# A change to a kernel

A Trainium2 kernel in raw Bass. Each change is traced through the code before it is run; then its result is given, and at the end why.

## The inputs

From the reference program:

~~~python
kernel_name = 'mk_seq_preln_d1_jaxref_r4_7b5705'
_drawn_inputs = setup_inputs
def setup_inputs(seed: int=0):
    np.random.seed(seed)
    _w = jnp.asarray
    def _L0_attn_setup():
        import jax, jax.numpy as jnp
        import numpy as np
        D_MODEL = 512
        N_HEADS = 32
        N_KV_HEADS = 8
        D_K = D_MODEL // N_HEADS
        REPS = N_HEADS // N_KV_HEADS
        B, S = (2, 512)
        key = jax.random.key(seed)
        ks = jax.random.split(key, 6)
        sd = 1.0 / np.sqrt(D_MODEL)
        return {'x': jax.random.normal(ks[0], (B, S, D_MODEL), jnp.float32), 'Wq': jax.random.normal(ks[1], (D_MODEL, N_HEADS * D_K), jnp.float32) * sd, 'bq': jnp.zeros((N_HEADS * D_K,), jnp.float32), 'Wk': jax.random.normal(ks[2], (D_MODEL, N_KV_HEADS * D_K), jnp.float32) * sd, 'bk': jnp.zeros((N_KV_HEADS * D_K,), jnp.float32), 'Wv': jax.random.normal(ks[3], (D_MODEL, N_KV_HEADS * D_K), jnp.float32) * sd, 'bv': jnp.zeros((N_KV_HEADS * D_K,), jnp.float32), 'Wo': jax.random.normal(ks[4], (N_HEADS * D_K, D_MODEL), jnp.float32) * sd, 'bo': jnp.zeros((D_MODEL,), jnp.float32)}
    _L0_attn_in = _L0_attn_setup()
    def _L0_ffn_setup():
        import jax, jax.numpy as jnp
        import numpy as np
        NUM_EXPERTS_PER_TOK = 2
        key = jax.random.key(seed)
        k1, k2, k3, k4 = jax.random.split(key, 4)
        B, S, D, O, E = (4, 512, 512, 512, 8)
        x = jax.random.normal(k1, (B, S, D), dtype=jnp.float32)
        gate_w = jax.random.normal(k2, (E, D), dtype=jnp.float32) * (1.0 / np.sqrt(D))
        expert_w = jax.random.normal(k3, (E, O, D), dtype=jnp.float32) * (1.0 / np.sqrt(D))
        expert_b = jax.random.normal(k4, (E, O), dtype=jnp.float32) * 0.01
        return {'x': x, 'gate_w': gate_w, 'expert_w': expert_w, 'expert_b': expert_b}
    _L0_ffn_in = _L0_ffn_setup()
    _d = {'L0_attn_x': _L0_attn_in['x'], 'L0_attn_Wq': _L0_attn_in['Wq'], 'L0_attn_bq': _L0_attn_in['bq'], 'L0_attn_Wk': _L0_attn_in['Wk'], 'L0_attn_bk': _L0_attn_in['bk'], 'L0_attn_Wv': _L0_attn_in['Wv'], 'L0_attn_bv': _L0_attn_in['bv'], 'L0_attn_Wo': _L0_attn_in['Wo'], 'L0_attn_bo': _L0_attn_in['bo'], 'L0_ffn_gate_w': _L0_ffn_in['gate_w'], 'L0_ffn_expert_w': _L0_ffn_in['expert_w'], 'L0_ffn_expert_b': _L0_ffn_in['expert_b']}
    _x0 = _d['L0_attn_x']
    _d['L0_attn_x'] = jax.random.normal(jax.random.fold_in(jax.random.key(seed), 1), (1, 2048, 512), dtype=_x0.dtype)
    del _x0
    return _d
def setup_inputs(seed=0):
    import zlib
    import numpy as np
    out = dict(_drawn_inputs(seed))
    spreads = {'L0_attn_bq': (0.0, 0.312),
     'L0_attn_bk': (0.0, 0.8),
     'L0_attn_bv': (0.0, 0.1),
     'L0_attn_bo': (0.0, 0.1)}
    factors = {'L0_ffn_expert_b': 8.0}
    for name, (base, spread) in spreads.items():
        noise = np.random.default_rng([zlib.crc32(name.encode()), seed]).standard_normal(out[name].shape)
        drawn = base * np.exp(spread * noise) if base else spread * noise
        out[name] = jnp.asarray(drawn.astype(out[name].dtype))
    for name, factor in factors.items():
        out[name] = (out[name] * factor).astype(out[name].dtype)
    return out
~~~

## The kernel

This version passes the check below. Parts that the changes do not touch are left out, as marked.

~~~python
from contextlib import ExitStack
import concourse.bass as bass
from concourse import mybir
ALU = mybir.AluOpType
ACT = mybir.ActivationFunctionType
AX = mybir.AxisListType
F32 = mybir.dt.float32
BF16 = mybir.dt.bfloat16
U32 = mybir.dt.uint32
F32R = mybir.dt.float32r
P = 128
EPS = 1e-5
def preln_attention_moe(nc, x, Wq, bq, Wk, bk, Wv, bv, Wo, bo, gate_w, expert_w, expert_b, out):
    _, T, D = x.shape
    E = gate_w.shape[1]
    KVD = Wk.shape[1]
    DK = 16
    G = KVD // DK
    REP = D // KVD
    KD = D // P
    CH = 512
    NC = T // CH
    TT = CH // P
    NKT = T // P
    NKC = T // CH
    N = G * NC
# ... lines 27 to 30 left out
    CROW = NTERM * DK
    SROW = CROW + 3
    SLOTS = 8
    LEAD = 2
    PRING = 16
# ... lines 36 to 42 left out
    NS = 2 * T // P + E - 1
    SR = 4
    slots_x = nc.dram_tensor("slots_x", [NS * P, D], F32).ap()
    slots_y = nc.dram_tensor("slots_y", [NS * P, D], F32).ap()
    q_parts = nc.dram_tensor("q_parts", [3, D, T], BF16).ap()
    k_parts = nc.dram_tensor("k_parts", [3, KVD, T], BF16).ap()
    heads_out = nc.dram_tensor("heads_out", [NC, P, TT, G + 1, REP * DK], F32).ap()
    x_t = x.rearrange("a (n p) d -> p (a n) d", p=P)
    out_t = out.rearrange("a (n p) d -> p (a n) d", p=P)
    with ExitStack() as ctx:
        def sb(name, shape, dt=F32):
            return ctx.enter_context(nc.sbuf_tensor(name, shape, dt))
        def sem(name):
            return ctx.enter_context(nc.semaphore(name))
# ... lines 57 to 64 stand in the diff
        bk_sb = sb("bk_sb", [P, 1])
        bo_sb = sb("bo_sb", [P, D])
        ones = sb("ones", [P, P])
        before = sb("before", [P, P])
# ... lines 69 to 72 left out
        slot_no = sb("slot_no", [1, NS, E])
# ... lines 74 to 77 left out
        mv2 = sb("mv2", [P, NKT, 2])
        std2 = sb("std2", [P, NKT])
        rstd2 = sb("rstd2", [P, NKT])
        eps_sb = sb("eps_sb", [P, 1])
# ... lines 82 to 95 left out
        def in_turn(*turns):
            made = []
            for turn in turns:
                with ExitStack() as stack:
                    made.append([stack.enter_context(nc.sbuf_tensor(name, shape, dt)) for name, shape, dt in turn])
            return made
        with nc.sbuf_tensor("we_raw", [P, E, KD, D], F32) as we_raw:
            pass
        we_lo = sb("we_lo", [P, E, KD, D], F32R)
        ((wo_raw, wo_hi), (wo_lo,), (xn2, logits, logits2, pick, first, second, chosen, top, g_exp, totals, counts,
# ... lines 106 to 108 left out
            [("xn2", [P, SR, D], F32),
# ... lines 110 to 123 left out
             ("expert_cmp", [1, NS, E], F32),
             ("expert_f", [1, NS], F32)])
        xs = sb("xs", [P, SR, D])
        ys = sb("ys", [P, SR, D])
        (arena_q, arena_k, arena_p, v_all), = in_turn(
            [("arena_q", [P, 8192], F32),
             ("arena_k", [P, 8192], F32),
# ... lines 131 to 139 stand in the diff
        qf = arena_k[:, 1792:4352].rearrange("p (u s) -> p u s", u=5)
        parts = arena_k[:, 4352:8192].bitcast(BF16).rearrange("p (u a s) -> p u a s", u=5, a=3)
        xn = arena_p[:, 0:2048].rearrange("p (n d) -> p n d", d=D)
        xT = arena_p[:, 2048:4096].rearrange("p (k s) -> p k s", k=KD)
        wq_sb = arena_p[:, 4096:6144].rearrange("p (k n) -> p k n", k=KD)
        wk_sb = arena_p[:, 6144:6656].rearrange("p (k n) -> p k n", k=KD)
        wv_sb = arena_p[:, 6656:7168].rearrange("p (k n) -> p k n", k=KD)
        bv_sb = arena_p[:, 7168:7680].rearrange("p (t n) -> p t n", t=TT)
        q_st = arena_q[:, :].bitcast(BF16).rearrange("p (c h s) -> p c h s", c=SLOTS, h=REP)
# ... lines 149 to 151 left out
        probs = arena_p[:, :].rearrange("p (r s) -> p r s", r=PRING)
        x_dma = [sem(f"x_dma{c}") for c in range(NC)]
# ... lines 154 to 179 left out
        pv_done = sem("pv_done")
# ... lines 181 to 193 left out
        onorm_ready = sem("onorm_ready")
        o_dma = sem("o_dma")
        at_dma = sem("at_dma")
        xr_dma = sem("xr_dma")
        xb_ready = sem("xb_ready")
        wo_split = sem("wo_split")
        we_split = sem("we_split")
        wlo_ready = sem("wlo_ready")
        elo_ready = sem("elo_ready")
        at_full = sem("at_full")
        at_hi = sem("at_hi")
        at_evac = sem("at_evac")
        wo_full = sem("wo_full")
        x2_ready = sem("x2_ready")
# ... lines 208 to 213 stand in the diff
        xt_evac = sem("xt_evac")
        gl_full = sem("gl_full")
        step_g = sem("step_g")
        gd_ready = sem("gd_ready")
# ... lines 218 to 230 left out
        bias_done = sem("bias_done")
        xs_dma = [sem(f"xs_dma{b}") for b in range(SR)]
        y_full = sem("y_full")
        y_evac = sem("y_evac")
# ... lines 235 to 237 left out
        sum2 = sem("sum2")
        out_dma = sem("out_dma")
        sp_passed = sem("sp_passed")
        dve_passed = sem("dve_passed")
        def ring_bank(entry):
            return SBANKS[RING.index(entry) % len(SBANKS)]
        B_OUT, B_MAX = ring_bank(("outputs", 0)), ring_bank(("maxima", 0))
        block = ctx.enter_context(nc.Block())
        @block.gpsimd
        def _(pool):
            pool.memset(ident[:, :], 0.0).then_inc(pool_step, 1)
# ... lines 249 to 269 left out
            pool.dma_start(wg_sb[:, :, :], gate_w.rearrange("(k p) n -> p k n", p=P)).then_inc(wc_dma, 16)
# ... lines 271 to 274 left out
            pool.wait_ge(zero_dma, 16 * NS)
# ... lines 276 to 282 left out
            pool.wait_ge(parts_stored, 1 + 16 * 5 * NC)
# ... lines 284 to 286 left out
            pool.wait_ge(v_evac, 1 + NC)
            with pool.Fori(0, G) as g:
                pool.wait_ge(pv_done, PRING // REP + NKT * NC * g)
                pool.tensor_copy(v_cur[:, :, 0:DK], v_all[:, :, bass.ds(g * DK, DK)]).then_inc(v_ready, 1)
            pool.wait_ge(wc_dma, 16 * (4 + E))
            pool.wait_ge(s_full, UNITS * N)
            for c in range(NC):
                pool.dma_start(x2_all[:, c * TT:(c + 1) * TT, :], x_t[:, c * TT:(c + 1) * TT, :]).then_inc(xr_dma, 16)
                pool.wait_ge(xr_dma, 16 * (c + 1))
                for t in range(TT):
                    tile = x2_all[:, c * TT + t, :]
# ... lines 298 to 310 stand in the diff
                    pool.indirect_dma_start(buf[:, n % SR, :], None, slots_y,
                                            bass.IndirectOffsetOnAxis(ap=slot_i[:, a, n:n + 1],
                                                                      axis=0)).then_inc(yt_dma[n % SR], 16)
        @block.sync
        def _(sp):
            for c in range(NC):
                if c == 1:
                    sp.wait_ge(x_dma[0], 16)
                    sp.sem_inc(x_ready, 1)
                sp.dma_start(x_all[:, c * TT:(c + 1) * TT, :], x_t[:, c * TT:(c + 1) * TT, :]).then_inc(x_dma[c], 16)
            for c in range(1, NC):
                sp.wait_ge(x_dma[c], 16)
                sp.sem_inc(x_ready, 1)
            def wait_first(s, value):
                sp.wait_ge(s, value)
                sp.sem_inc(sp_passed, 1)
            def store_parts(c, u):
                wait_first(parts_ready, 5 * c + u + 1)
                dst = k_parts if u == 0 else q_parts[:, (u - 1) * P:u * P, :]
# ... lines 330 to 334 left out
            def load_keys(groups, done):
                for t in range(NTERM):
                    src = k_parts[K_PART[t]].rearrange("(g d) s -> d g s", d=DK)
                    sp.dma_start(k_st[t * DK:(t + 1) * DK, groups, :], src[:, groups, :]).then_inc(done, 16)
            def load_queries(j):
                g, qc, slot = j // NC, j % NC, j % SLOTS
                for t in range(NTERM):
                    src = q_parts[Q_PART[t]].rearrange("(f d) s -> d f s", d=DK)
                    sp.dma_start(q_st[t * DK:(t + 1) * DK, bass.ds(slot, 1), :, :].squeeze(1),
                                 src[:, bass.ds(g * REP, REP), bass.ds(qc * CH, CH)]).then_inc(q_dma, 16)
                wait_first(q_dma, 16 * NTERM * (j + 1))
            def place_shift(j):
                wait_first(shift_ready, j + 1)
                for a in range(3):
                    dst = q_st[CROW + a:CROW + a + 1, bass.ds(j % SLOTS, 1), :, :].squeeze(1)
# ... lines 350 to 352 left out
            def store_heads(i):
                wait_first(onorm_ready, 1 + i + 1)
                slot = i + NC - 1
                dst = heads_out[bass.ds(slot % NC, 1)].squeeze(0)
                sp.dma_start(dst[:, :, bass.ds(slot // NC, 1), :].squeeze(2),
                             o_norm[:, :, :, :].rearrange("p t h d -> p t (h d)")).then_inc(o_dma, 16)
            store_parts(NC - 1, 0)
            sp.wait_ge(parts_stored, 1 + 16 * (5 * (NC - 1) + 1))
# ... lines 361 to 365 left out
            sp.wait_ge(parts_stored, 1 + 16 * 5 * NC)
# ... lines 367 to 375 left out
            with sp.Fori(N - SLOTS, N - 2) as i:
                store_heads(i)
                place_shift(i + 1)
            def load_heads(c):
                src = heads_out[bass.ds(c, 1)].squeeze(0)
                sp.dma_start(at[:, bass.ds((c + 1) % 2, 1), :, :].squeeze(1),
                             src[:, :, 1:G + 1, :].rearrange("p t g f -> p t (g f)")).then_inc(at_dma, 16)
            sp.wait_ge(o_dma, 1 + 16 * (N - 2))
            sp.wait_ge(v_ready, G)
# ... lines 385 to 395 stand in the diff
                load_heads(c)
            def load_slots(s, b):
                sp.dma_start(xs[:, b, :], slots_x[bass.ds(s * P, P), :]).then_inc(xs_dma[b], 16)
            def store_slots(s, b):
                wait_first(y_evac, SR + s + 1)
                sp.dma_start(slots_y[bass.ds(s * P, P), :], ys[:, b, :]).then_inc(ys_dma[b], 16)
            for b in range(SR):
                sp.wait_ge(sc_dma[b], 32 * (NKT // SR))
            for b in range(SR):
# ... lines 405 to 416 stand in the diff
                wait_first(sum2, SR + n + 1)
                sp.dma_start(out_t[:, bass.ds(n, 1), :], x2_all[:, bass.ds(n, 1), :]).then_inc(out_dma, 16)
            sp.wait_ge(out_dma, 16 * NKT)
        @block.scalar
        def _(act):
            for s, n in ((t_evac, 2), (proj_evac, 5), (p_ready, 3)):
                act.sem_inc(s, n)
# ... lines 424 to 431 left out
            def evacuate_transposes(n, dst, t):
                act.wait_ge(t_full, n + 1)
                act.activation(dst[:, :, t * P:(t + 1) * P],
                               bank[:, 6 + t % 2, :].rearrange("p (k s) -> p k s", k=KD),
                               ACT.Copy).then_inc(t_evac, 1)
            def deviation(c):
                act.wait_ge(mv_ready, c + 1)
                act.activation(std[:, :], mv[:, :, 1], ACT.Sqrt, bias=eps_sb[:, 0:1]).then_inc(std_ready, 1)
            def project_chunk(c, last):
# ... lines 441 to 443 left out
                if not last:
                    deviation(c + 1)
                act.wait_ge(parts_stored, 1 + 16 * 5 * c)
                for u in range(5):
                    act.wait_ge(proj_full, 5 * c + u + 1)
                    bias = bk_sb[:, 0:1] if u == 0 else bq_sb[:, u - 1:u]
                    act.activation(qf[:, u, :], bank[:, u, :], ACT.Identity, bias=bias).then_inc(proj_evac, 1)
                    act.wait_ge(proj_evac, 5 + 5 * c + u + 1)
                    act.activation(parts[:, u, 0, :], qf[:, u, :], ACT.Copy).then_inc(hi_ready, 1)
            deviation(0)
            with act.Fori(0, NC - 1) as c:
                project_chunk(c, False)
# ... lines 456 to 462 stand in the diff
                act.activation(o_acc[:, :], bank[:, 6, :], ACT.Copy).then_inc(o_ready, 1)
            with act.Fori(0, N) as i:
                for u in range(UNITS):
# ... lines 466 to 468 left out
                    if u % REP == 0:
                        act.wait_ge(pv_done, NKT * i + u // REP + 1)
                    act.activation(probs[:, u % PRING, :], bank[:, ring_bank(("score", u)), :],
                                   ACT.Exp, scale=SCALE).then_inc(p_ready, 1)
# ... lines 473 to 496 stand in the diff
            def output_evac(s, b):
# ... lines 498 to 517 stand in the diff
            for s in range(NS // SR * SR, NS):
                slot_step(s, s % SR)
        @block.tensor
        def _(pe):
            pe.wait_ge(ident_ready, 1)
            pe.wait_ge(consts, 4)
            def transpose_tile(n, src, ready, t):
                pe.wait_ge(ready, n[0])
                pe.wait_ge(t_evac, n[1])
                for k in range(KD):
                    mm = pe.transpose(bank[:, 6 + t % 2, k * P:(k + 1) * P], src[:, t, k * P:(k + 1) * P], ident[:, :])
                mm.then_inc(t_full, 1)
            with pe.Fori(0, NC) as c:
# ... lines 531 to 534 left out
                for u in range(5):
                    pe.wait_ge(proj_evac, 5 * c + u + 1)
                    for k in range(KD):
                        w = wk_sb[:, k, :] if u == 0 else wq_sb[:, k, (u - 1) * P:u * P]
                        mm = pe.matmul(bank[:, u, :], w, xT[:, k, :], start=(k == 0), stop=(k == KD - 1))
                    mm.then_inc(proj_full, 1)
                pe.wait_ge(v_evac, c + 1)
                for t in range(TT):
                    for k in range(KD):
                        mm = pe.matmul(bank[:, 5, t * KVD:(t + 1) * KVD], xT[:, k, t * P:(t + 1) * P],
                                       wv_sb[:, k, :], start=(k == 0), stop=(k == KD - 1))
                mm.then_inc(v_full, 1)
            def max_unit(j, m):
                h, qt, half = m // (2 * TT), m // 2 % TT, m % 2
                pe.wait_ge(m_done, MUNITS * j + m + 1)
                qo = (j % SLOTS) * (REP * CH) + h * CH + qt * P
                for q in range(2):
                    mm = pe.matmul(bank[:, 2 + 2 * (m % 2) + q, :], q_flat[0:CROW, bass.ds(qo, P)],
                                   k_flat[0:CROW, bass.ds((j // NC) * T + (2 * half + q) * CH, CH)],
                                   start=True, stop=True)
                mm.then_inc(m_full, 1)
            def max_transpose(j):
                pe.wait_ge(maxq_ready, j + 1)
                pe.transpose(bank[0:REP * TT, B_MAX, 0:P], max_q[:, :], ident[:, :]).then_inc(mT_full, 1)
            def ring_bank_free(i, entry):
# ... lines 560 to 565 left out
                elif kind == "outputs":
                    pe.wait_ge(onorm_ready, 2 + i)
                else:
                    pe.wait_ge(neg_ready, min(i, N - 2) + 3 if isinstance(i, int) else i + 3)
            def score_unit(i, u):
# ... lines 571 to 573 left out
                pe.matmul(bank[:, ring_bank(("score", u)), :], k_flat[0:SROW, bass.ds((i // NC) * T + kt * P, P)],
                          q_flat[0:SROW, bass.ds(qo, CH)], start=True, stop=True).then_inc(s_full, 1)
            def value_product(i, kt):
                pe.wait_ge(p_ready, len(SBANKS) + UNITS * i + REP * (kt + 1))
                for h in range(REP):
                    mm = pe.matmul(bank[32 * h:32 * h + 32, 6, :], v_cur[:, kt, :],
                                   probs[:, (REP * kt + h) % PRING, :],
                                   start=(kt == 0), stop=(kt == NKT - 1))
                mm.then_inc(pv_done, 1)
            def output_transpose(i):
                pe.wait_ge(o_ready, i + 1)
                if isinstance(i, int) and i == N:
                    pe.wait_ge(p_ready, len(SBANKS) + UNITS * N)
                else:
                    ring_bank_free(i, ("outputs", 0))
                for t in range(TT):
                    mm = pe.transpose(bank[:, B_OUT, t * P:(t + 1) * P], o_acc[:, t * P:(t + 1) * P], ident[:, :])
                mm.then_inc(oT_full, 1)
            pe.wait_ge(proj_evac, 5 + 5 * NC)
            pe.wait_ge(v_evac, 1 + NC)
# ... lines 594 to 603 left out
            def attention_step(i, kt, with_max, with_shift):
# ... lines 605 to 609 left out
                if kt >= 1:
                    if kt == 1:
                        pe.wait_ge(v_ready, i // NC + 1)
# ... lines 613 to 636 left out
            other_steps(N - LEAD - 1, True, True)
            for i in range(N - LEAD, N):
                first_step(i, False)
                other_steps(i, False, i < N - 1)
            value_product(N - 1, NKT - 1)
            output_transpose(N)
            def product(out_, lhs, rhs, first=True, last=True):
                terms = [(lhs[0], rhs[0]), (lhs[1], rhs[0]), (lhs[0], rhs[1])]
                for q, (a, w) in enumerate(terms):
                    for k in range(KD):
                        mm = pe.matmul(out_, a(k), w(k), start=(q == 0 and k == 0), stop=(q == 2 and k == KD - 1))
                return mm
# ... lines 649 to 676 stand in the diff
                    mm = pe.transpose(bank[:, 5 + b, k * P:(k + 1) * P], src[:, k * P:(k + 1) * P], ident[:, :])
# ... lines 678 to 695 stand in the diff
            pe.wait_ge(tot_ready, 1)
            pe.matmul(bank[:, 4, 0:P + E], before[:, :], chosen[:, :, :].rearrange("p n e -> p (n e)"),
                      start=True, stop=False)
            pe.matmul(bank[:, 4, 0:P + E], totals[:, :], before_tile[:, :, :].rearrange("p n e -> p (n e)"),
                      start=False, stop=True).then_inc(rank_full, 1)
            with pe.Fori(0, NKT // 2) as m:
                for b in range(2):
                    n = 2 * m + b
                    pe.wait_ge(gw_ready, n + 1)
                    pe.transpose(bank[:, 7, b * P:(b + 1) * P], g_pad[:, b, :], ident[:, :]).then_inc(gT_full, 1)
                    pe.wait_ge(gT_evac, n + 1)
                    pe.wait_ge(bias_done, n + 1)
# ... lines 708 to 719 stand in the diff
                         lambda k: we_lo[:, bass.ds(expert, 1), k, :].squeeze(1)]).then_inc(y_full, 1)
            pe.wait_ge(elo_ready, E)
            pe.wait_ge(expert_ready, 1)
            pe.wait_ge(bias_done, 2 + NKT)
            transpose_slots(0, 0)
            with pe.Fori(0, NS // SR) as m:
                for b in range(SR):
                    slot_step(m * SR + b, b)
            for s in range(NS // SR * SR, NS):
                slot_step(s, s % SR)
        @block.vector
# ... lines 731 to 737 stand in the diff
            dve.memset(v_cur[:, :, DK:2 * DK], 1.0).then_inc(consts, 1)
            dve.memset(g_pad[:, :, :], 0.0).then_inc(consts, 1)
            dve.memset(be_sb[:, :], 0.0).then_inc(consts, 1)
            dve.wait_ge(ident_ready, 1)
            dve.reduce_sum(gates[:, 0, :], ident[:, :].rearrange("p (n e) -> p e n", e=E), AX.X).then_inc(consts, 1)
            dve.wait_ge(consts, 5)
            dve.tensor_copy(before_tile[:, :, :], gates[:, 0:1, :].to_broadcast([P, NKT + 1, E])).then_inc(eye_ready, 1)
            def chain(s, base):
                n = [0]
                def link(ins):
# ... lines 748 to 750 left out
                    dve.sem_inc(dve_passed, 1)
                return link
            STEPS_N, STEPS_S = TT * 2 + 1, 5 * 2
            def normalise_chunk(c):
# ... lines 755 to 760 left out
                dve.sem_inc(mv_ready, 1)
# ... lines 762 to 765 left out
                for t in range(TT):
                    dve.tensor_scalar(xn[:, t, :], x_all[:, bass.ds(c * TT + t, 1), :].squeeze(1), mv[:, t, 0:1],
                                      rstd[:, t:t + 1], ALU.subtract, ALU.mult).then_inc(xn_ready, 1)
            def split_chunk(c):
                link = chain(step_s, STEPS_S * c)
                for u in range(5):
                    dve.wait_ge(hi_ready, 5 * c + u + 1)
                    link(dve.tensor_tensor(qf[:, u, :], qf[:, u, :], parts[:, u, 0, :], ALU.subtract))
                    link(dve.tensor_copy(parts[:, u, 1, :], qf[:, u, :]))
                    dve.tensor_tensor(parts[:, u, 2, :], qf[:, u, :], parts[:, u, 1, :],
                                      ALU.subtract).then_inc(parts_ready, 1)
                dve.wait_ge(v_full, c + 1)
                dve.tensor_tensor(v_all[:, bass.ds(c * TT, TT), :], bank[:, 5, :].rearrange("p (t n) -> p t n", t=TT),
                                  bv_sb[:, :, :], ALU.add).then_inc(v_evac, 1)
            normalise_chunk(0)
            with dve.Fori(0, NC - 1) as c:
# ... lines 782 to 790 stand in the diff
                               AX.X).then_inc(m_done, 1)
            def combine_max(j):
                dve.wait_ge(m_done, 2 + MUNITS * (j + 1))
                dve.reduce_max(max_q[:, :], max_kc[:, :].rearrange("p (r c) -> p r c", c=2),
                               AX.X).then_inc(maxq_ready, 1)
            def make_shift(j, part):
                base = 3 * j
                if part == 0:
                    dve.wait_ge(mT_full, j + 1)
                    dve.wait_ge(shift_dma, 1 + 48 * j)
                    dve.tensor_scalar(negmax[:, :], bank[0:REP * TT, B_MAX, 0:P], -1.0, None,
                                      ALU.mult).then_inc(neg_ready, 1)
# ... lines 803 to 805 left out
                elif part == 2:
                    dve.wait_ge(step_m, base + 1)
                    dve.tensor_tensor(negmax[:, :], negmax[:, :], shift[:, 0, :], ALU.subtract).then_inc(step_m, 1)
# ... lines 809 to 811 left out
                else:
                    dve.wait_ge(step_m, base + 3)
                    dve.tensor_tensor(shift[:, 2, :], negmax[:, :], shift[:, 1, :],
                                      ALU.subtract).then_inc(shift_ready, 1)
            def normalise(i):
                dve.wait_ge(oT_full, i + 1)
                dve.wait_ge(o_dma, 1 + 16 * i)
                o = bank[:, B_OUT, :].rearrange("p (t h f) -> p t h f", t=TT, h=REP)
                dve.reciprocal(o_rec[:, :, :, :], o[:, :, :, DK:DK + 1]).then_inc(rec_ready, 1)
                dve.wait_ge(rec_ready, i + 1)
                dve.tensor_tensor(o_norm[:, :, :, :], o[:, :, :, 0:DK], o_rec[:, :, :, :].to_broadcast([P, TT, REP, DK]),
                                  ALU.mult).then_inc(onorm_ready, 1)
# ... lines 824 to 843 left out
                    dve.wait_ge(maxq_ready, i + LEAD + 1)
            with dve.Fori(0, N - LEAD) as i:
                round_(i, True, True)
# ... lines 847 to 862 stand in the diff
                    dve.sem_inc(dve_passed, 1)
# ... lines 864 to 881 stand in the diff
                dve.tensor_copy(mv2[:, bass.ds(c * TT, TT), :], mv[:, :, :]).then_inc(step_c, 1)
# ... lines 883 to 894 stand in the diff
                                  ALU.subtract, ALU.mult).then_inc(xn2_ready, 1)
            def transposed_lo(q, b):
# ... lines 897 to 911 stand in the diff
            link(dve.memset(chosen[:, NKT:NKT + 1, :], 0.0))
            link(dve.tensor_copy(logits[:, :, :], bank[:, 7, 0:NKT * E].rearrange("p (n e) -> p n e", e=E)))
            def choose(src, a, mask):
                link(dve.reduce_max(top[:, 2 * a, :, :].squeeze(2), src[:, :, :], AX.X))
                link(dve.tensor_tensor(pick[:, :, :], src[:, :, :], top[:, 2 * a, :, :].to_broadcast(tok), ALU.is_equal))
                link(dve.tensor_tensor(pick[:, :, :], pick[:, :, :], rev[:, :, :], ALU.mult))
                link(dve.reduce_max(top[:, 2 * a + 1, :, :].squeeze(2), pick[:, :, :], AX.X))
# ... lines 919 to 921 left out
            link(dve.scalar_tensor_tensor(logits2[:, :, :], first[:, :, :], -3e38, logits[:, :, :], ALU.mult, ALU.add))
            choose(logits2, 1, second)
            dve.tensor_tensor(chosen[:, 0:NKT, :], first[:, :, :], second[:, :, :], ALU.add).then_inc(chosen_ready, 1)
            dve.tensor_tensor(g_exp[:, 0, :, :], top[:, 2, :, :], top[:, 0, :, :], ALU.subtract).then_inc(gd_ready, 1)
            dve.wait_ge(tot_full, 1)
            dve.tensor_copy(totals[:, :], bank[:, 4, 256:256 + P]).then_inc(tot_ready, 1)
# ... lines 928 to 952 left out
            link(dve.tensor_tensor(first[:, :, :], first[:, :, :], g_w[:, 0, :, :].to_broadcast(tok), ALU.mult))
            link(dve.tensor_tensor(second[:, :, :], second[:, :, :], g_w[:, 1, :, :].to_broadcast(tok), ALU.mult))
            link(dve.tensor_tensor(gates[:, :, :], first[:, :, :], second[:, :, :], ALU.add))
            def gate_columns(n, b):
                dve.tensor_copy(g_pad[:, b, 0:E], gates[:, bass.ds(n, 1), :].squeeze(1)).then_inc(gw_ready, 1)
            def add_bias(n, b):
                tile = x2_all[:, bass.ds(n, 1), :].squeeze(1)
                dve.wait_ge(bias_full, n + 1)
# ... lines 961 to 966 stand in the diff
                        dve.wait_ge(sc_dma[(n + 2) % SR], 32 * ((n + 2) // SR))
                        dve.sem_inc(dve_passed, 1)
                    normalise_tile(n + 2, (n + 2) % SR)
                add_bias(n, n % 2)
# ... lines 971 to 982 stand in the diff
                dve.scalar_tensor_tensor(x2_all[:, n, :], xs[:, n % SR, :], g_w[:, 0, n, :], x2_all[:, n, :],
                                         ALU.mult, ALU.add).then_inc(sum1, 1)
                dve.wait_ge(sum1, n + 1)
                dve.scalar_tensor_tensor(x2_all[:, n, :], ys[:, n % SR, :], g_w[:, 1, n, :], x2_all[:, n, :],
                                         ALU.mult, ALU.add).then_inc(sum2, 1)
# ... lines 988 to 1010 left out
~~~

## The check

Each version is built for the chip and then run in the instruction-level simulator with its race detector on. The run must end, and the outputs must be finite and agree with the reference within bounds. A version can fail by a data race, a semaphore race, a deadlock, NaN or inf, wrong values, a read of memory that it has not written, or a refusal by the build. The simulator fills memory that was never written with NaN and refuses most reads of bytes that still belong to an earlier tile.

## Change 1, to the kernel above

~~~diff
--- before.py
+++ after.py
@@ -57,8 +57,6 @@
         bank = ctx.enter_context(nc.psum_tensor("bank", [P, 8, CH], F32))
         v_cur = sb("v_cur", [P, NKT, 2 * DK])
         wg_sb = sb("wg_sb", [P, KD, E])
-        wg_hi = sb("wg_hi", [P, KD, E], F32R)
-        wg_lo = sb("wg_lo", [P, KD, E], F32R)
         be_sb = sb("be_sb", [P, D])
         ident = sb("ident", [P, P])
         bq_sb = sb("bq_sb", [P, KD])
@@ -131,9 +129,13 @@
              ("arena_p", [P, 8192], F32),
              ("v_all", [P, NKT, KVD], F32)])
         x2_all = sb("x2_all", [P, NKT, D])
-        EA = 6
-        (_, atT_hi, atT_lo, at), (we_hi, x2T_hi, x2T_lo) = in_turn(
-            [("we_hi_early", [P, EA, KD, D], F32R), ("atT_hi", [P, 2, KD, P], F32R), ("atT_lo", [P, 2, KD, P], F32R),
+        EA = 4
+        (_, xg, xgT, lgT, _, atT_hi, atT_lo, at), (we_hi, x2T_hi, x2T_lo) = in_turn(
+            [("we_hi_early", [P, EA, KD, D], F32R),
+             ("xg", [P, 2, D], F32), ("xgT", [P, 2, KD, P], F32),
+             ("lgT", [E, CH], F32),
+             ("spare", [P, 3 * D], F32),
+             ("atT_hi", [P, 2, KD, P], F32R), ("atT_lo", [P, 2, KD, P], F32R),
              ("at", [P, 2, TT, D], F32)],
             [("we_hi", [P, E, KD, D], F32R), ("x2T_hi", [P, 2, KD, P], F32R), ("x2T_lo", [P, 2, KD, P], F32R)])
         x_all = arena_q[:, 0:8192].rearrange("p (n d) -> p n d", d=D)
@@ -208,6 +210,11 @@
         step_c = sem("step_c")
         mv2_ready = sem("mv2_ready")
         std2_ready = sem("std2_ready")
+        xg_ready = sem("xg_ready")
+        gt_full = sem("gt_full")
+        gt_evac = sem("gt_evac")
+        lg_full = sem("lg_full")
+        lgT_ready = sem("lgT_ready")
         xn2_ready = sem("xn2_ready")
         xt_full = sem("xt_full")
         xt_hi = sem("xt_hi")
@@ -298,13 +305,13 @@
                     pool.tensor_tensor(tile, tile, bo_sb[:, :], ALU.add).then_inc(xb_ready, 1)
             pool.wait_ge(slots_ready, 1)
             for n in range(NKT):
-                pool.wait_ge(xn2_ready, NKT + n + 1)
+                pool.wait_ge(xn2_ready, n + 1)
                 for a in range(2):
                     pool.indirect_dma_start(slots_x, bass.IndirectOffsetOnAxis(ap=slot_i[:, a, n:n + 1], axis=0),
                                             xn2[:, n % SR, :], None).then_inc(sc_dma[n % SR], 16)
             for b in range(SR):
                 pool.wait_ge(ys_dma[b], 16 * (len(range(b, NS, SR)) + 1))
-            pool.wait_ge(xt_evac, 2 + NKT + NS)
+            pool.wait_ge(xt_evac, 2 + NS)
             for n in range(NKT):
                 pool.wait_ge(sum2, n + 1)
                 for a, buf in enumerate((xs, ys)):
@@ -385,11 +392,13 @@
             load_heads(0)
             store_heads(N - 2)
             place_shift(N - 1)
-            for i in (N - 1, N):
-                store_heads(i)
+            store_heads(N - 1)
+            sp.wait_ge(o_dma, 1 + 16 * N)
+            sp.wait_ge(at_dma, 16)
+            sp.wait_ge(pv_done, PRING // REP + NKT * N)
+            load_heads(1)
+            store_heads(N)
             sp.wait_ge(o_dma, 1 + 16 * (N + 1))
-            sp.wait_ge(at_dma, 16)
-            load_heads(1)
             with sp.Fori(2, NC) as c:
                 wait_first(at_full, TT * (c - 1))
                 wait_first(at_dma, 16 * c)
@@ -405,12 +414,12 @@
                 load_slots(b, b)
             with sp.Fori(0, (NS - SR) // SR) as m:
                 for b in range(SR):
-                    wait_first(xt_full, NKT + m * SR + b + 1)
+                    wait_first(xt_full, m * SR + b + 1)
                     load_slots((m + 1) * SR + b, b)
                     store_slots(m * SR + b, b)
             for s in range((NS - SR) // SR * SR, NS):
                 if s + SR < NS:
-                    sp.wait_ge(xt_full, NKT + s + 1)
+                    sp.wait_ge(xt_full, s + 1)
                     load_slots(s + SR, s % SR)
                 store_slots(s, s % SR)
             with sp.Fori(0, NKT) as n:
@@ -456,7 +465,6 @@
             project_chunk(NC - 1, True)
             act.wait_ge(wc_dma, 16 * (4 + E))
             act.activation(wo_hi[:, :, :], wo_raw[:, :, :], ACT.Copy).then_inc(wo_split, 1)
-            act.activation(wg_hi[:, :, :], wg_sb[:, :, :], ACT.Copy).then_inc(wo_split, 1)
             act.activation(exp_warm[:, :], eps_sb[:, :], ACT.Exp)
             def copy_outputs(i):
                 act.wait_ge(pv_done, PRING // REP + NKT * i)
@@ -473,24 +481,44 @@
             copy_outputs(N)
             def hi(dst, src):
                 return act.activation(dst, src, ACT.Copy)
-            def expert_hi(e, dst):
-                hi(dst, we_raw[:, bass.ds(e, 1), :, :].squeeze(1)).then_inc(we_split, 1)
-            def attention_hi(c):
-                for t in range(TT):
-                    act.wait_ge(at_full, TT * c + t + 1)
-                    hi(atT_hi[:, t % 2, :, :],
-                       bank[:, 2 + t % 2, :].rearrange("p (k s) -> p k s", k=KD)).then_inc(at_hi, 1)
+            def expert_hi(e):
+                hi(we_hi[:, bass.ds(e, 1), :, :].squeeze(1), we_raw[:, bass.ds(e, 1), :, :].squeeze(1)).then_inc(we_split, 1)
+            def attention_hi(n, t):
+                act.wait_ge(at_full, n + 1)
+                hi(atT_hi[:, t % 2, :, :], bank[:, 2 + t % 2, :].rearrange("p (k s) -> p k s", k=KD)).then_inc(at_hi, 1)
+            def gate_evac(g, t):
+                act.wait_ge(gt_full, g + 1)
+                act.activation(xgT[:, t % 2, :, :], bank[:, t % 2, :].rearrange("p (k s) -> p k s", k=KD),
+                               ACT.Copy).then_inc(gt_evac, 1)
+            def logits_evac(k):
+                act.wait_ge(lg_full, k + 1)
+                act.activation(lgT[:, :], bank[0:E, 6, :], ACT.Copy).then_inc(lgT_ready, 1)
+            def chunk(c, with_gate, last):
+                for t in range(TT):
+                    if not (last and t == TT - 1):
+                        attention_hi(TT * c + t + 1, t + 1)
+                    if with_gate:
+                        gate_evac(TT * (c - 1) + t, t)
+                        if t == 0 and not (isinstance(c, int) and c == 1):
+                            logits_evac(c - 2)
+                    if t == 1:
+                        expert_hi(c)
+                act.wait_ge(mv2_ready, c + 1)
+                act.activation(std2[:, bass.ds(TT * c, TT)], mv2[:, bass.ds(TT * c, TT), 1],
+                               ACT.Sqrt, bias=eps_sb[:, 0:1]).then_inc(std2_ready, 1)
             act.wait_ge(pv_done, PRING // REP + NKT * N)
-            with act.Fori(0, NC - 1) as c:
-                attention_hi(c)
-                for q in range(2):
-                    expert_hi(2 * c + q, we_hi[:, bass.ds(2 * c + q, 1), :, :].squeeze(1))
-            attention_hi(NC - 1)
-            act.wait_ge(mv2_ready, NC)
-            act.activation(std2[:, :], mv2[:, :, 1], ACT.Sqrt, bias=eps_sb[:, 0:1]).then_inc(std2_ready, 1)
-            act.wait_ge(wo_full, NKT)
-            for e in range(EA, E):
-                hi(we_hi[:, e, :, :], we_raw[:, e, :, :]).then_inc(we_split, 1)
+            attention_hi(0, 0)
+            chunk(0, False, False)
+            chunk(1, True, False)
+            with act.Fori(2, NC - 1) as c:
+                chunk(c, True, False)
+            chunk(NC - 1, True, True)
+            for t in range(TT):
+                gate_evac(TT * (NC - 1) + t, t)
+                if t == 0:
+                    logits_evac(NC - 2)
+            logits_evac(NC - 1)
+            act.wait_ge(gl_full, 1)
             def transposed_hi(q, b):
                 act.wait_ge(xt_full, q + 1)
                 hi(x2T_hi[:, b, :, :], bank[:, 5 + b, :].rearrange("p (k s) -> p k s", k=KD)).then_inc(xt_hi, 1)
@@ -498,20 +526,19 @@
                 act.wait_ge(y_full, s + 1)
                 act.wait_ge(ys_dma[b], 16 * (s // SR + 1) if isinstance(s, int) else 16 * (s // SR) + 16)
                 act.activation(ys[:, b, :], bank[:, b, :], ACT.Copy).then_inc(y_evac, 1)
-            with act.Fori(0, NKT // 2) as m:
-                for b in range(2):
-                    transposed_hi(2 * m + b, b)
             act.wait_ge(gd_ready, 1)
             act.activation(g_exp[:, 1, :, :], g_exp[:, 0, :, :], ACT.Exp).then_inc(ge_ready, 1)
+            for e in range(EA, E):
+                expert_hi(e)
             with act.Fori(0, NKT // 2) as m:
                 for b in range(2):
                     act.wait_ge(gT_full, 2 * m + b + 1)
                     act.activation(g_padT[:, b, :], bank[:, 7, b * P:(b + 1) * P], ACT.Copy).then_inc(gT_evac, 1)
             def slot_step(s, b):
                 if not (isinstance(s, int) and s == NS - 1):
-                    transposed_hi(NKT + s + 1, (b + 1) % 2)
+                    transposed_hi(s + 1, (b + 1) % 2)
                 output_evac(s, b)
-            transposed_hi(NKT, 0)
+            transposed_hi(0, 0)
             with act.Fori(0, NS // SR) as m:
                 for b in range(SR):
                     slot_step(m * SR + b, b)
@@ -649,28 +676,61 @@
             pe.wait_ge(m_done, 2 + MUNITS * N)
             pe.wait_ge(o_ready, N + 1)
             pe.wait_ge(p_ready, len(SBANKS) + UNITS * N)
-            pe.wait_ge(wlo_ready, 2)
+            pe.wait_ge(wlo_ready, 1)
             def transpose_attention(n, t, half):
                 pe.wait_ge(at_evac, n + 1)
                 for k in range(KD):
                     mm = pe.transpose(bank[:, 2 + t % 2, k * P:(k + 1) * P], at[:, half, t, k * P:(k + 1) * P], ident[:, :])
                 mm.then_inc(at_full, 1)
-            def attention_chunk(c, half, last):
-                for t in range(TT):
-                    if t < TT - 1:
-                        transpose_attention(c * TT + t + 1, t + 1, half)
-                    elif not last:
-                        pe.wait_ge(at_dma, 16 * (c + 2))
-                        transpose_attention(c * TT + TT, 0, 1 - half)
-                    pe.wait_ge(at_evac, 2 + TT * c + t + 1)
-                    pe.wait_ge(x2_ready, TT * c + t + 1)
-                    product(bank[:, 4 + t % 2, :],
-                            [lambda k: atT_hi[:, t % 2, k, :], lambda k: atT_lo[:, t % 2, k, :]],
-                            [lambda k: wo_hi[:, k, :], lambda k: wo_lo[:, k, :]]).then_inc(wo_full, 1)
+            def gate_transpose(g):
+                pe.wait_ge(xg_ready, g + 1)
+                pe.wait_ge(gt_evac, g + 1)
+                for k in range(KD):
+                    mm = pe.transpose(bank[:, g % 2, k * P:(k + 1) * P], xg[:, g % 2, k * P:(k + 1) * P], ident[:, :])
+                mm.then_inc(gt_full, 1)
+            def gate_logits(g):
+                k, t = g // TT, g % TT
+                if t == 0 and k > 0:
+                    pe.wait_ge(lgT_ready, k)
+                pe.wait_ge(gt_evac, 2 + g + 1)
+                for d in range(KD):
+                    mm = pe.matmul(bank[0:E, 6, t * P:(t + 1) * P], wg_sb[:, d, :], xgT[:, g % 2, d, :],
+                                   start=(d == 0), stop=(d == KD - 1))
+                if t == TT - 1:
+                    mm.then_inc(lg_full, 1)
+            def logits_back(k):
+                pe.wait_ge(lgT_ready, k + 1)
+                for t in range(TT):
+                    n = k * TT + t
+                    mm = pe.transpose(bank[:, 7, n * E:(n + 1) * E], lgT[:, t * P:(t + 1) * P], ident[0:E, 0:E])
+                return mm
+            def attention_chunk(c, half):
+                for t in range(TT):
+                    n, g = c * TT + t, (c - 1) * TT + t
+                    if c < NC:
+                        if t < TT - 1:
+                            transpose_attention(n + 1, t + 1, half)
+                        elif c < NC - 1:
+                            pe.wait_ge(at_dma, 16 * (c + 2))
+                            transpose_attention(n + 1, 0, 1 - half)
+                        pe.wait_ge(at_evac, 2 + n + 1)
+                        pe.wait_ge(x2_ready, n + 1)
+                        product(bank[:, 4 + t % 2, :],
+                                [lambda k: atT_hi[:, t % 2, k, :], lambda k: atT_lo[:, t % 2, k, :]],
+                                [lambda k: wo_hi[:, k, :], lambda k: wo_lo[:, k, :]]).then_inc(wo_full, 1)
+                    if c >= 1:
+                        gate_transpose(g)
+                        if g >= 1:
+                            gate_logits(g - 1)
+                        if t == 2 and c >= 2:
+                            logits_back(c - 2)
+            pe.wait_ge(onorm_ready, N + 2)
             pe.wait_ge(at_dma, 16)
             transpose_attention(0, 0, 1)
-            for c in range(NC):
-                attention_chunk(c, (c + 1) % 2, c == NC - 1)
+            for c in range(NC + 1):
+                attention_chunk(c, (c + 1) % 2)
+            gate_logits(NKT - 1)
+            logits_back(NC - 1).then_inc(gl_full, 1)
             def transpose_x(q, b, src):
                 pe.wait_ge(xt_evac, q + 1)
                 for k in range(KD):
@@ -678,18 +738,6 @@
                 mm.then_inc(xt_full, 1)
             def halves(b):
                 return [lambda k: x2T_hi[:, b, k, :], lambda k: x2T_lo[:, b, k, :]]
-            pe.wait_ge(onorm_ready, N + 2)
-            pe.wait_ge(x2_ready, 2 + NKT)
-            pe.wait_ge(xn2_ready, 1)
-            transpose_x(0, 0, xn2[:, 0, :])
-            for n in range(NKT):
-                if n < NKT - 1:
-                    pe.wait_ge(xn2_ready, n + 2)
-                    transpose_x(n + 1, (n + 1) % 2, xn2[:, (n + 1) % SR, :])
-                pe.wait_ge(xt_evac, 2 + n + 1)
-                mm = product(bank[:, 7, n * E:(n + 1) * E], halves(n % 2),
-                             [lambda k: wg_hi[:, k, :], lambda k: wg_lo[:, k, :]])
-            mm.then_inc(gl_full, 1)
             pe.wait_ge(chosen_ready, 1)
             pe.matmul(bank[:, 4, 256:256 + P], chosen[:, 0:NKT, :].rearrange("p n e -> p (n e)"), ones[:, :],
                       start=True, stop=True).then_inc(tot_full, 1)
@@ -708,12 +756,12 @@
                     pe.matmul(bank[:, b, :], g_padT[:, b, :], be_sb[:, :], start=True, stop=True).then_inc(bias_full, 1)
             def transpose_slots(s, b):
                 pe.wait_ge(xs_dma[b], 16 * (s // SR + 1) if isinstance(s, int) else 16 * (s // SR) + 16)
-                transpose_x(NKT + s, b % 2, xs[:, b, :])
+                transpose_x(s, b % 2, xs[:, b, :])
             def slot_step(s, b):
                 expert = pe.value_load(expert_i[0:1, bass.ds(s, 1)], min_val=0, max_val=E - 1)
                 if not (isinstance(s, int) and s == NS - 1):
                     transpose_slots(s + 1, (b + 1) % SR)
-                pe.wait_ge(xt_evac, 2 + NKT + s + 1)
+                pe.wait_ge(xt_evac, 2 + s + 1)
                 pe.wait_ge(y_evac, s + 1)
                 product(bank[:, b, :], halves(b % 2),
                         [lambda k: we_hi[:, bass.ds(expert, 1), k, :].squeeze(1),
@@ -731,7 +779,7 @@
         def _(dve):
             for s, n in ((v_evac, 1), (parts_stored, 1), (pv_done, PRING // REP), (m_done, 2), (neg_ready, 1),
                          (shift_dma, 1), (onorm_ready, 1), (o_dma, 1), (x2_ready, 2),
-                         (at_evac, 2), (xt_evac, 2), (bias_done, 2), (y_evac, SR), (sum2, SR),
+                         (at_evac, 2), (gt_evac, 2), (xt_evac, 2), (bias_done, 2), (y_evac, SR), (sum2, SR),
                          *((ys_dma[b], 16) for b in range(SR))):
                 dve.sem_inc(s, n)
             dve.memset(eps_sb[:, :], EPS).then_inc(consts, 1)
@@ -782,9 +830,8 @@
                 normalise_chunk(c + 1)
                 split_chunk(c)
             split_chunk(NC - 1)
-            dve.wait_ge(wo_split, 2)
+            dve.wait_ge(wo_split, 1)
             dve.tensor_tensor(wo_lo[:, :, :], wo_raw[:, :, :], wo_hi[:, :, :], ALU.subtract).then_inc(wlo_ready, 1)
-            dve.tensor_tensor(wg_lo[:, :, :], wg_sb[:, :, :], wg_hi[:, :, :], ALU.subtract).then_inc(wlo_ready, 1)
             def reduce_unit(j, m):
                 dve.wait_ge(m_full, MUNITS * j + m + 1)
                 dve.reduce_max(max_kc[:, m:m + 1], bank[:, 2 + 2 * (m % 2):4 + 2 * (m % 2), :].rearrange("p a s -> p (a s)"),
@@ -847,16 +894,27 @@
             round_(N - 2, False, True)
             round_(N - 1, False, False)
             normalise(N)
-            def expert_lo(e, e_hi):
+            def expert_lo(e):
                 dve.wait_ge(we_split, e + 1)
-                dve.tensor_tensor(we_lo[:, bass.ds(e, 1), :, :].squeeze(1), we_raw[:, bass.ds(e, 1), :, :].squeeze(1), e_hi,
-                                  ALU.subtract).then_inc(elo_ready, 1)
+                dve.tensor_tensor(we_lo[:, bass.ds(e, 1), :, :].squeeze(1), we_raw[:, bass.ds(e, 1), :, :].squeeze(1),
+                                  we_hi[:, bass.ds(e, 1), :, :].squeeze(1), ALU.subtract).then_inc(elo_ready, 1)
             def attention_lo(n, t):
                 dve.wait_ge(at_hi, n + 1)
                 dve.tensor_tensor(atT_lo[:, t % 2, :, :], bank[:, 2 + t % 2, :].rearrange("p (k s) -> p k s", k=KD),
                                   atT_hi[:, t % 2, :, :], ALU.subtract).then_inc(at_evac, 1)
-            STEPS_C = TT * 2 + 1
-            def attention_chunk(c, last):
+            STEPS_C = TT * 2 + 2
+            def gate_tile(g, t):
+                dve.wait_ge(gt_evac, g + 1)
+                dve.sem_inc(dve_passed, 1)
+                dve.tensor_scalar(xg[:, t % 2, :], x2_all[:, bass.ds(g, 1), :].squeeze(1),
+                                  mv2[:, bass.ds(g, 1), 0], rstd2[:, bass.ds(g, 1)],
+                                  ALU.subtract, ALU.mult).then_inc(xg_ready, 1)
+            def deviations(c):
+                dve.wait_ge(std2_ready, c)
+                dve.reciprocal(rstd2[:, bass.ds(TT * (c - 1), TT)], std2[:, bass.ds(TT * (c - 1), TT)]).then_inc(step_c, 1)
+                dve.wait_ge(step_c, STEPS_C * c)
+                dve.sem_inc(dve_passed, 1)
+            def attention_chunk(c, with_gate, last):
                 base = STEPS_C * c
                 def passed(step):
                     dve.wait_ge(step_c, base + step)
@@ -864,18 +922,22 @@
                 for t in range(TT):
                     if not (last and t == TT - 1):
                         attention_lo(c * TT + t + 1, t + 1)
+                    if with_gate:
+                        if t == 0:
+                            deviations(c)
+                        gate_tile(TT * (c - 1) + t, t)
                     tile = x2_all[:, bass.ds(c * TT + t, 1), :].squeeze(1)
                     dve.wait_ge(wo_full, TT * c + t + 1)
                     dve.wait_ge(xb_ready, TT * c + t + 1)
                     dve.tensor_tensor(tile, bank[:, 4 + t % 2, :], tile, ALU.add).then_inc(x2_ready, 1)
-                    if t == 0:
-                        expert_lo(c, we_hi[:, bass.ds(c, 1), :, :].squeeze(1))
-                    else:
+                    if t > 0:
                         passed(2 * t - 1)
                         dve.bn_aggr(mv[:, t - 1, :], stats[:, t - 1, :]).then_inc(step_c, 1)
                     dve.wait_ge(x2_ready, 2 + TT * c + t + 1)
                     dve.sem_inc(dve_passed, 1)
                     dve.bn_stats(stats[:, t, :], tile).then_inc(step_c, 1)
+                    if t == 2:
+                        expert_lo(c)
                 passed(2 * TT - 1)
                 dve.bn_aggr(mv[:, TT - 1, :], stats[:, TT - 1, :]).then_inc(step_c, 1)
                 passed(2 * TT)
@@ -883,12 +945,13 @@
                 passed(2 * TT + 1)
                 dve.sem_inc(mv2_ready, 1)
             attention_lo(0, 0)
-            with dve.Fori(0, NC - 1) as c:
-                attention_chunk(c, False)
-            attention_chunk(NC - 1, True)
-            dve.wait_ge(std2_ready, 1)
-            dve.reciprocal(rstd2[:, :], std2[:, :]).then_inc(step_c, 1)
-            dve.wait_ge(step_c, STEPS_C * NC + 1)
+            attention_chunk(0, False, False)
+            with dve.Fori(1, NC - 1) as c:
+                attention_chunk(c, True, False)
+            attention_chunk(NC - 1, True, True)
+            deviations(NC)
+            for t in range(TT):
+                gate_tile(TT * (NC - 1) + t, t)
             def normalise_tile(n, b):
                 dve.tensor_scalar(xn2[:, b, :], x2_all[:, bass.ds(n, 1), :].squeeze(1),
                                   mv2[:, bass.ds(n, 1), 0], rstd2[:, bass.ds(n, 1)],
@@ -897,15 +960,6 @@
                 dve.wait_ge(xt_hi, q + 1)
                 dve.tensor_tensor(x2T_lo[:, b, :, :], bank[:, 5 + b, :].rearrange("p (k s) -> p k s", k=KD),
                                   x2T_hi[:, b, :, :], ALU.subtract).then_inc(xt_evac, 1)
-            for n in range(2):
-                normalise_tile(n, n)
-            with dve.Fori(0, NKT // SR) as m:
-                for b in range(SR):
-                    transposed_lo(SR * m + b, b % 2)
-                    if b < 2:
-                        normalise_tile(SR * m + b + 2, b + 2)
-                    else:
-                        normalise_tile((SR * m + b + 2) % NKT, b - 2)
             link = chain(step_g, 0)
             tok = [P, NKT, E]
             dve.wait_ge(gl_full, 1)
@@ -961,6 +1015,8 @@
                 dve.tensor_tensor(tile, bank[:, b, :], tile, ALU.add).then_inc(bias_done, 1)
             gate_columns(0, 0)
             gate_columns(1, 1)
+            for n in range(2):
+                normalise_tile(n, n)
             for n in range(NKT):
                 if n + 2 < NKT:
                     if n + 2 >= SR:
@@ -971,12 +1027,11 @@
                 if n + 2 < NKT:
                     gate_columns(n + 2, n % 2)
                 if n % 4 == 3:
-                    e = E // 2 + n // 4
-                    expert_lo(e, we_hi[:, e, :, :])
+                    expert_lo(EA + n // 4)
             with dve.Fori(0, (NS - 1) // 2) as m:
                 for b in range(2):
-                    transposed_lo(NKT + 2 * m + b, b)
-            transposed_lo(NKT + NS - 1, 0)
+                    transposed_lo(2 * m + b, b)
+            transposed_lo(NS - 1, 0)
             for n in range(NKT):
                 dve.wait_ge(yt_dma[n % SR], 32 * (n // SR + 1))
                 dve.wait_ge(bias_done, 2 + n + 1)
~~~

### Trace

1. The hunks, in order.
 - `wg_hi` and `wg_lo` go.
 - `EA` becomes 4, and the early turn gains `xg`, `xgT`, `lgT` and `spare`.
 - Five semaphores are added.
 - Pool waits on `xn2_ready` and `xt_evac` lose NKT.
 - SP issues `load_heads(1)` before `store_heads(N)`, behind a `pv_done` wait.
 - SP waits on `xt_full` lose NKT.
 - ACT loses the `wg_hi` split. Its tail becomes `chunk` with gate evacuation, logits evacuation, a per-chunk Sqrt, and experts 4..7 after `gd_ready`.
 - PE gets `gate_transpose` (banks 0/1), `gate_logits` (bank 6) and `logits_back` (bank 7). The old xn2 logits loop goes.
 - DVE gets `gate_tile` and `deviations`, and `STEPS_C` becomes 10. The first xn2 pass goes, and tiles 0 and 1 are normalised after `gate_columns`.

2. Constants: T=2048, D=512, E=8, NC=4, TT=4, NKT=16, N=32, NS=39.
 Early turn in KiB: we_hi_early 0-32, xg 32-36, xgT 36-40, lgT 40-42, spare 42-48, atT_hi 48-52, atT_lo 52-56, at 56-72.
 Late turn: we_hi 0-64, x2T_hi 64-68, x2T_lo 68-72. Both total 72, as before, and `wg_hi`/`wg_lo` free space.
 `x2_all` (32 KiB) lies on arena_q. The turn then covers arena_k (0-32), arena_p (32-64) and v_all (64-72). `spare` keeps `atT_hi` and `at` where they were.

3. Is `load_heads(1)` too early? It writes `at` half 0 (56-64), the end of probs. `sp.wait_ge(pv_done, PRING // REP + NKT * N)` is 4+512=516, reached only after the last value product, so probs is dead.
 On the source side, `store_heads(i)` uses slot i+3, so chunk 1, group 8 is i=30. `o_dma >= 1+16*32` covers stores 0..31. No later store is in flight, so the count is exact. `load_heads(2)` needs i=31 and `load_heads(3)` needs i=32; the `1+16*(N+1)` wait precedes both.
 Does the `pv_done` wait stall anyone? The last value products need no later SP work, and `normalise(N)` needs only store 31, already issued. No cycle.

4. New buffers over old bytes.
 `xg` is first written by DVE in chunk 1, after DVE waited `wo_full` in chunk 0. PE issues those products after all value products and the full `p_ready` wait.
 `xgT` and `lgT` are written by ACT after `gt_full` and `lg_full`, later still.
 `we_hi[4..7]` (32-64) covers xg, xgT, lgT, atT and at half 0. ACT first does `act.wait_ge(gl_full, 1)`, raised by PE's last read of all of them. The Trainium skill's TensorE page states that matmuls start and complete in program order, so that increment covers the earlier reads.

5. Gate ring, with `gt_evac` seeded at 2.
 `gate_tile(g)` waits g+1, so evacuation g-2 is done and transpose g-2 has read `xg[g%2]`. g=0 and g=1 pass on the seed; g=2 needs one real evacuation.
 `gate_transpose(g)` has the same wait, which frees bank g%2.
 Can ACT overwrite `xgT[g%2]` before `gate_logits(g-2)` has read it? PE issues `gate_logits(g-2)` before `gate_transpose(g)`, and ACT waits `gt_full >= g+1`. Closed by PE order.
 `gate_logits(g)` waits 2+g+1, so evacuation g is in.

6. Logits ring.
 `lg_full` k+1 comes from `gate_logits(4k+3)`, at c=k+2, t=0; for k=3 it follows the loop.
 ACT: chunk 2 evacuates k=0, chunk 3 k=1, then the tail k=2 and k=3, each in matching order.
 `lgT` is overwritten for k only after `lg_full` k+1, and `logits_back(k-1)` stands at c=k+1, t=2, earlier on PE.
 Bank 6 is rewritten at t=0, k>0 only after `lgT_ready >= k`. Its first use follows `o_ready >= N+1`.
 Each four-matmul group finishes before the next `start`, so clearing written bits does no harm. Bank 7 columns n*8..n*8+8 match the DVE rearrange.

7. Operands. `wg_sb[:, d, :]` is F32 [128,8] and `xgT` is F32 [128,128], giving [8,128] in `bank[0:E, 6, ...]`. The transpose takes [8,128] with an 8x8 identity to [128,8].
 Has `wg_sb` arrived when PE reads it? ACT waits `wc_dma` 16*(4+E) before `wo_hi`; `wo_split` leads DVE to `wlo_ready`, which PE awaits. Ordered by that chain. The remaining counts 1 and 1 match one split and one subtraction.

8. DVE counts. Chunk 0 adds 4 stats, 4 aggregates and 1 copy, making 9. `deviations(1)` adds one and waits 10. Chunk 1 has base 10, its first `passed(1)` is 11, and it ends at 19; `deviations(2)` waits 20. The tail `deviations(4)` waits 40. All agree.
 Sqrt for chunk c-1 waits `mv2_ready >= c`, and the DVE reciprocal waits `std2_ready >= c`. The slices are disjoint across chunks.

9. Cycle test, chunk 2, t=0.
 DVE: `attention_lo(9)`, `deviations(2)`, `gate_tile(4)`, then `wo_full >= 9`.
 ACT: Sqrt for chunk 1, `attention_hi(9)`, `gate_evac(4)`, `logits_evac(0)`.
 PE: transpose 9, product 8, gate transpose 4, `gate_logits(3)`.
 PE's product 8 needs no xg; gate transpose 4 needs `gate_tile(4)`, which stands before DVE's wait on product 8. ACT's Sqrt needs only the end of DVE chunk 1, and tile 8's hi precedes it. No loop forms.
 At c=3, t=3 no next transpose is issued, and ACT and DVE skip tile 16 through `last`. In the tail (c=4), tiles 12..15 match on all three engines.

10. Removed `x2_ready >= 2+NKT` on PE: who protects bank 5? The next writer of banks 4 and 5 waits `chosen_ready`, a later DVE instruction than the add of tile 15. Banks 0/1 and 6 were evacuated before `lgT_ready`, which PE awaited. Bank 7 is rewritten after `gw_ready`, following DVE's logits copy.

11. xn2 overlies the wo buffers; its first write is now after `gl_full`, with all products finished. `xn2_ready` counts 1..16 and Pool waits n+1. Tile 4 reuses slot 0 behind `sc_dma[0] >= 32`. `normalise_tile(n)` precedes `add_bias(n)` on DVE for every n, since tiles 0 and 1 come first.
 Slot transposes number 39. DVE covers 19*2+1, ACT and PE use s+1 with `xt_evac` seeded at 2, and Pool's 41 equals 2+39.
 Experts: ACT does 0..3 in chunks and 4..7 after; DVE does 0..3 at t=2 and then `EA + n//4` = 4..7. `elo_ready` reaches 8.

12. Weighing. No fault stands in the printed lines. The riskiest new access is `load_heads(1)` writing over the tail of probs before the last store. It is closed by `sp.wait_ge(pv_done, PRING // REP + NKT * N)` together with the `o_dma` wait. The gate logits remain full F32, so expert choice should hold. What is left is risk in unseen lines; the forecast is a pass.

Verdict before the run: it passes the check (chance of passing: 86 in 100).

### Result

The version passed the check.

## Why change 1 passed

A near version deadlocked:

~~~text
DeadlockException: Deadlock detected!
simulate(): machine quiescent with 18 timeline(s) still parked — deadlock:
  core 0 I-1484: parked on SemWait { wait: SyncWait { sync_type: semaphore, id: 153, ant_name: Some("at_full"), wait_mode: sem_ge_imm, wait_value: Some(5), wait_reg: None }, receive_overhead_ns: 8 }
  core 0 I-175: parked on SemWait { wait: SyncWait { sync_type: semaphore, id: 178, ant_name: Some("slots_ready"), wait_mode: sem_ge_imm, wait_value: Some(1), wait_reg: None }, receive_overhead_ns: 8 }
[cut]
~~~

From that version to this one:

~~~diff
--- before.py
+++ after.py
@@ -502,5 +502,6 @@
                         if t == 0 and not (isinstance(c, int) and c == 1):
                             logits_evac(c - 2)
-                expert_hi(c)
+                    if t == 1:
+                        expert_hi(c)
                 act.wait_ge(mv2_ready, c + 1)
                 act.activation(std2[:, bass.ds(TT * c, TT)], mv2[:, bass.ds(TT * c, TT), 1],
@@ -930,7 +931,5 @@
                     dve.wait_ge(xb_ready, TT * c + t + 1)
                     dve.tensor_tensor(tile, bank[:, 4 + t % 2, :], tile, ALU.add).then_inc(x2_ready, 1)
-                    if t == 0:
-                        expert_lo(c)
-                    else:
+                    if t > 0:
                         passed(2 * t - 1)
                         dve.bn_aggr(mv[:, t - 1, :], stats[:, t - 1, :]).then_inc(step_c, 1)
@@ -938,4 +937,6 @@
                     dve.sem_inc(dve_passed, 1)
                     dve.bn_stats(stats[:, t, :], tile).then_inc(step_c, 1)
+                    if t == 2:
+                        expert_lo(c)
                 passed(2 * TT - 1)
                 dve.bn_aggr(mv[:, TT - 1, :], stats[:, TT - 1, :]).then_inc(step_c, 1)
~~~

The tightest place is the pairing of ACT's `expert_hi(c)` with DVE's `expert_lo(c)`, which waits `we_split >= c + 1`. In the near version ACT split expert 0 only after its tile loop, whose last turn waits `at_full >= 5`. DVE asked for that split at t = 0, having evacuated tiles 0 and 1, so `at_evac` stood at 2 + 2 = 4. PE could then transpose tile 3 (`at_full` = 4), but product 2 needs `at_evac >= 5`, and tile 4's transpose stands behind that product. ACT waits for PE, PE for DVE, DVE for ACT. The message prints the ACT link, `at_full` with wait_value 5; the other two follow from the code.

In the passing version `if t == 1: expert_hi(c)` comes after tile 2's evacuation, `at_full >= 3`, which needs only one real `attention_lo`. From chunk 1 it also follows gate tile 1, which DVE produces in its own t = 1. DVE asks at t = 2, when all of that is issued.

Before the change `expert_lo` also stood at t = 0, but `attention_hi(c)` ended at tile 4c + 3. Chunk 0 then needed `at_full >= 4`, just reachable. The deciding rule, from the code: a split must not stand behind a tile that needs DVE work placed after the matching wait.

The trace in hindsight. The forecast was right. One statement in step 12 is false: the gate logits do not "remain full F32". Before the change they were three-term products of the F32R halves `x2T_hi`/`x2T_lo` and `wg_hi`/`wg_lo`; the change makes them single F32 products of `xgT` and `wg_sb`. The other steps hold. Step 9 came nearest, tracing chunk 2 at t = 0 and finding "No loop forms", but it left `we_split` out of its lists. Step 11 counted the splits, "DVE does 0..3 at t=2", without testing where ACT's `expert_hi` stands against that wait, so the closest risk was never closed. Step 12 put the main risk at `load_heads(1)`, which its two waits do close. The result settles the unseen-line doubt of step 12 for the simulator and this check only; a run on a chip is not run.

To carry over. When a loop on one engine is skewed by a tile, recheck every cross-engine wait inside it: for the first trip, find the highest count the producer must see before its increment, and whether the waiting engine has already issued the work behind that count.
